# A change to a kernel

A Trainium2 kernel in raw Bass. Each change is traced through the code before it is run; then its result is given, and at the end why.

## The inputs

From the reference program:

~~~python
kernel_name = 'mk_conv_preact_d2_conv_nchw256_r2_3f93f1'
~~~

The reference program's inputs, by name, type and shape:

~~~text
x: float32 [2, 128, 32, 32]
L0_conv_Wq: float32 [8, 16, 16]
L0_conv_bq: float32 [8, 16]
L0_conv_Wk: float32 [8, 16, 16]
L0_conv_bk: float32 [8, 16]
L0_conv_Wv: float32 [8, 16, 16]
L0_conv_bv: float32 [8, 16]
L0_conv_Wp: float32 [8, 16, 16]
L0_conv_bp: float32 [8, 16]
L1_conv_conv_w: float32 [128, 1, 7, 7]
L1_conv_conv_b: float32 [128]
L1_conv_ln_g: float32 [128]
L1_conv_ln_b: float32 [128]
L1_conv_w1: float32 [128, 512]
L1_conv_b1: float32 [512]
L1_conv_w2: float32 [512, 128]
L1_conv_b2: float32 [128]
~~~

## The kernel

This version passes the check below. Parts that the changes do not touch are left out, as marked.

~~~python
from contextlib import ExitStack
import concourse.bass as bass
from concourse import mybir
F32 = mybir.dt.float32
BF16 = mybir.dt.bfloat16
F32R = mybir.dt.float32r
ACT = mybir.ActivationFunctionType
ALU = mybir.AluOpType
AX = mybir.AxisListType
P = 128
B = 2
HEADS, D = 8, 16
SIDE = 32
N = SIDE * SIDE
T = B * HEADS
NT = N // P
HALF = N // 2
PARTS = 2
TERMS = 3
STACK = TERMS * D
ROWS = STACK + PARTS
MAXIMA, VALUES = 64, 0
CELLS = 3
Q_ORDER = (0, 0, 1)
K_ORDER = (0, 1, 0)
SCALE = float(D) ** -0.5
VW = 32
PR = 4
KS = 7
PAD = KS // 2
WIDE = SIDE + 2 * PAD
PADDED = WIDE * WIDE
SHIFTS = 4
CG = P // SHIFTS
GROUPS = P // CG
SPAN = 2
TAPS = GROUPS * KS * SPAN
HID = 4 * P
FC = HID // P
PE_RUNS = (7, 10)
DVE_TAPS = (12, 14)
PE_TAPS = tuple(n // SPAN * KS + n % SPAN * SHIFTS for n in PE_RUNS)
PE_ROWS = tuple(-(-n // SPAN) for n in PE_RUNS)
POOL_TAPS = KS * KS - PE_TAPS[0] - DVE_TAPS[0]
PIECES = ((0, 0, N), (1, 0, HALF), (1, HALF, N))
OUTPUTS = PIECES[:-1] + ((1, HALF, HALF + N // 4), (1, HALF + N // 4, N))
SPLIT = tuple(max(SIDE // 2, SIDE // 2 + n - 1 - PAD) for n in PE_ROWS)
TOP = tuple(n + PAD for n in SPLIT)
GN_EPS = 1e-5
LN_EPS = 1e-6
(C_GROUP, C_WQ, C_WK) = range(0, 3 * P, P)
(V_BQ, V_BK, V_BP, V_CB, V_G, V_B, V_B2, V_B1) = range(3 * P, 3 * P + 8)
C_SOON = V_B1 + FC
(C_WV, C_WP, C_ID, C_CENTRE, C_MEAN, C_ONES, C_MASK) = range(C_SOON, C_SOON + 7 * P, P)
C_TAPS = C_MASK + CG
C_CONV = C_TAPS + TAPS
C_END = C_CONV + KS * KS
SUMS_INSIDE = 2 * (2 * KS - 2)
AHEAD = 2 * NT - 3
LATER = 2
UT_AT = 128
GN_AT = 384
TURN_AT = 4
BANKS = (4, 5, 7)
FINISH = {(HEADS, 6): ("oc", 0), (HEADS + 1, 0): ("oc", 1), (HEADS + 1, 2): ("proj", 0), (HEADS + 1, 6): ("proj", 1),
          (T - 2, 4): ("mean",), (T - 2, 6): ("var",)}
def uses_of_banks():
    uses = []
    for n in range(T * NT):
        t, j = divmod(n, NT)
        uses += [("half", n, c) for c in range(2)]
        if j == TURN_AT:
            uses.append(("turn", t))
        if (t, j) in FINISH:
            uses.append(FINISH[t, j])
    return uses
def cell_of(t):
    return t % CELLS * N
def build(nc, x, wpack, bvrow, ones3, w1, w2, out):
    pad_dram = nc.dram_tensor("pad_dram", (P, PADDED + SHIFTS), F32, kind="Internal").ap()
    uses = uses_of_banks()
    bank_of = {use: BANKS[n % len(BANKS)] for n, use in enumerate(uses)}
    previous = {use: uses[n - len(BANKS)] for n, use in enumerate(uses) if n >= len(BANKS)}
    with ExitStack() as ctx:
        def sb(name, shape, dt=F32):
            return ctx.enter_context(nc.sbuf_tensor(name, shape, dt))
        def sem(name):
            return ctx.enter_context(nc.semaphore(name))
        xs = sb("xs", [P, B, N])
        xn = sb("xn", [P, B, N])
        w = sb("w", [P, C_END])
        bv = sb("bv", [P, 1])
        bout = sb("bout", [P, 1])
        hl = sb("hl", [P, B, 2, PARTS, N], F32R)
        qs = sb("qs", [P, CELLS * N], F32R)
        ks = sb("ks", [P, CELLS * N], F32R)
        minus = sb("minus", [PARTS, N])
        yc2 = sb("yc2", [P, B, N])
        diag = sb("diag", [P, N])
        va = sb("va", [P, T * NT * VW])
        pr = sb("pr", [P, PR, N])
        mx = sb("mx", [P, 2, NT])
        mparts = sb("mparts", [P, 2, PARTS * NT], F32R)
        mrows = sb("mrows", [PARTS * NT, 2, P], F32R)
        u = sb("u", [P, 2, 2 * P])
        us = sb("us", [P, 2, 2 * P])
        rden = sb("rden", [P, 2, 4, 2])
        ot = sb("ot", [P, NT, T * D])
        rowsums = sb("rowsums", [P, SIDE, KS])
        inside = sb("inside", [P, N])
        nshift = sb("nshift", [P, B])
        oc = sb("oc", [P, B, N])
        x1 = xs
        xpad = sb("xpad", [P, PADDED + SHIFTS])
        xr = sb("xr", [P, GROUPS, PADDED + SHIFTS])
        wt = sb("wt", [P, TAPS, CG])
        gn_tiles = [[sb(f"gn{k}_{n}", [P, m]) for n, m in (("stats", 12), ("chan", 2), ("dev", 1), ("spread", 1),
                                                           ("vareps", 1), ("rstd", 1), ("mean", 1))]
                    for k in range(2 * B)]
        variance = sb("variance", [P, len(PIECES), N // 4])
        vareps = sb("vareps", [P, len(PIECES), NT])
        rstd = sb("rstd", [P, len(PIECES), NT])
        zeros = sb("zeros", [P, NT])
        power = sb("power", [P, NT])
        loaded = sb("loaded", [P, 1])
        warm = sb("warm", [P, HALF], BF16)
        b1s = sb("b1s", [P, FC])
        w1s = sb("w1s", [P, HID])
        w1g = sb("w1g", [P, HID])
        w2s = sb("w2s", [P, FC, P])
        ps = ctx.enter_context(nc.psum_tensor("ps", [P, 8, HALF], F32))
        sm = [ps[:, 2 * i:2 * i + 2, :].rearrange("p a n -> p (a n)") for i in range(2)]
        st = [ps[:, b, :] for b in (4, 5)]
        pv = ps[:, 6, :]
        mi = ps[:, 7, :]
        def bank(*use):
            return ps[:, bank_of[use], :]
        def mt_of(s):
            return (bank("turn", s - 1) if s else mi)[0:PARTS * NT, 0:P]
        def ut_of(t):
            return (bank("turn", t + 1) if t + 1 < T else mi)[:, UT_AT:UT_AT + 2 * P]
        def otp_of(t):
            return (us[:, t % 2, :] if t < T - 2 else ut_of(t)).rearrange("p (k q v) -> p q k v", q=4, v=VW)
        halves = [hl[:, b, :, :, :].rearrange("p i r n -> p (i r n)").bitcast(F32) for b in range(B)]
        spare = halves[1]
        acc = [spare[:, b * N:(b + 1) * N] for b in range(B)]
        acc_pool = halves[0][:, 0:N]
        product = halves[0][:, N:2 * N]
        y = [xn[:, b, :] for b in range(B)]
        yc = [yc2[:, b, :] for b in range(B)]
        sq = y
        yn = yc2
        hid = [halves[0].rearrange("p (f n) -> p f n", f=FC), pr]
        fin = [oc[:, b, :] for b in range(B)]
        lower = ps[:, 4:6, :].rearrange("p a n -> p (a n)")
        upper = ps[:, 6:8, :].rearrange("p a n -> p (a n)")
        projected = [sm, [upper, lower]]
        conv_out = sm[0]
        centred = sm[1]
        mlp_out = lower
        lnb = mi[:, GN_AT + 4 * B + 1:GN_AT + 4 * B + 1 + FC]
        def var_out(k):
            return sm[0][:, 0:quarter(k)] if k == 0 else pv[:, P * k:P * k + quarter(k)]
        def scale_out(k):
            return sm[0] if k == 0 else mi
        def quarter(k):
            return (PIECES[k][2] - PIECES[k][1]) // 4
        def tiles(k):
            return (PIECES[k][2] - PIECES[k][1]) // P
        def var_turned(k):
            return sm[0][:, HALF:HALF + NT] if k == 0 else pv[:, 3 * P + NT * k:3 * P + NT * k + tiles(k)]
        out_v = pv[:, 0:2 * P]
        ident = w[:, C_ID:C_ID + P]
        centre = w[:, C_CENTRE:C_CENTRE + P]
        group = w[:, C_GROUP:C_GROUP + P]
        ones = w[:, C_ONES:C_ONES + P]
        def vec(c, n=1):
            return w[:, c:c + n]
        def image(tile):
            return tile.rearrange("p (a c) -> p a c", c=SIDE)
        def window(k, tap):
            _, lo, hi = PIECES[k]
            dy, dx = tap // KS, tap % KS
            return xpad[:, 0:PADDED].rearrange("p (a c) -> p a c", c=WIDE)[
                :, lo // SIDE + dy:hi // SIDE + dy, dx:dx + SIDE]
        def weight(tap):
            return w[:, C_CONV + tap:C_CONV + tap + 1]
        made = {}
        def S(name, b=None):
            full = name if b is None else f"{name}_{b}"
            if full not in made:
                made[full] = sem(full)
            return made[full]
        s_ready = sem("s_ready")
        max_done = sem("max_done")
        m_step = sem("m_step")
        mt_ready = sem("mt_ready")
        mt_done = sem("mt_done")
        s_mrow = [sem(f"s_mrow{r}") for r in range(2)]
        st_ready = sem("st_ready")
        exp_done = sem("exp_done")
        pv_done = sem("pv_done")
        u_ready = sem("u_ready")
        us_ready = sem("us_ready")
        ot_ready = sem("ot_ready")
        rd_ready = sem("rd_ready")
        ot_done = sem("ot_done")
        block = ctx.enter_context(nc.Block())
        def gn_out(n, k):
            where = bank(("mean", "var")[k]) if n == B else mi
            return where[:, GN_AT + 2 * n + k:GN_AT + 2 * n + k + 1]
        def gn_half(v, n, c, source, *arrived):
            v.wait_ge(*arrived)
            nc.vector.bn_stats(gn_tiles[n][0][:, 6 * c:6 * c + 6],
                               source[:, c * HALF:(c + 1) * HALF]).then_inc(S("gn_stats"), 1)
        def gn_aggregate(v, n):
            v.wait_ge(S("gn_stats"), 2 * n + 2)
            nc.vector.bn_aggr(gn_tiles[n][1][:, :], gn_tiles[n][0][:, :]).then_inc(S("gn_chan"), 1)
        def gn_spread(v, n):
            _, chan, dev, spread, _, _, mean = gn_tiles[n]
            v.wait_ge(S("gn_mean"), n + 1)
            v.wait_ge(S("gn_chan"), n + 1)
            nc.vector.tensor_copy(mean[:, :], gn_out(n, 0)).then_inc(S("gn_mean2"), 1)
            v.wait_ge(S("gn_mean2"), n + 1)
            nc.vector.tensor_tensor(dev[:, :], chan[:, 0:1], mean[:, :], ALU.subtract).then_inc(S("gn_dev"), 1)
            v.wait_ge(S("gn_dev"), n + 1)
            nc.vector.scalar_tensor_tensor(out=spread[:, :], in0=dev[:, :], scalar=dev[:, 0:1], in1=chan[:, 1:2],
                                           op0=ALU.mult, op1=ALU.add).then_inc(S("gn_spread"), 1)
        def gn_vareps(v, n):
            v.wait_ge(S("gn_var"), n + 1)
            nc.vector.tensor_scalar(gn_tiles[n][4][:, :], gn_out(n, 1), GN_EPS, None, ALU.add)\
                .then_inc(S("gn_ve"), 1)
        def gn_shift(v, n):
            rs, mean = gn_tiles[n][5:7]
            v.wait_ge(S("gn_rstd"), n + 1)
            nc.vector.tensor_scalar(nshift[:, n - B:n - B + 1], mean[:, 0:1], rs[:, 0:1], -1.0, ALU.mult, ALU.mult)\
                .then_inc(S("gn_shift"), 1)
        def gn_apply(v, n, source, dest, done):
            rs, mean = gn_tiles[n][5:7]
            v.wait_ge(S("gn_rstd"), n + 1)
            nc.vector.tensor_scalar(dest, source, mean[:, 0:1], rs[:, 0:1],
                                    ALU.subtract, ALU.mult).then_inc(done, 1)
        def gn_pe_mean(t, n):
            t.wait_ge(S("gn_chan"), n + 1)
            nc.tensor.matmul(gn_out(n, 0), group, gn_tiles[n][1][:, 0:1], start=True, stop=True)\
                .then_inc(S("gn_mean"), 1)
        def gn_pe_var(t, n):
            t.wait_ge(S("gn_spread"), n + 1)
            nc.tensor.matmul(gn_out(n, 1), group, gn_tiles[n][3][:, :], start=True, stop=True)\
                .then_inc(S("gn_var"), 1)
        def gn_pool(g, n):
            ve, rs = gn_tiles[n][4:6]
            g.wait_ge(S("gn_ve"), n + 1)
            nc.gpsimd.tensor_tensor(rs[:, :], ve[:, :], power[:, 0:1], ALU.pow).then_inc(S("gn_rstd"), 1)
        def stack(queue, i, t, n, blocks=range(TERMS)):
            order, dst = ((Q_ORDER, qs), (K_ORDER, ks))[i]
            queue.wait_ge(S(f"part{i}{n}", t // HEADS), 2 - t // HEADS)
            h = t % HEADS
            for g in blocks:
                if order[g] == n:
                    queue.dma_start(
                        dst[MAXIMA + g * D:MAXIMA + (g + 1) * D, cell_of(t):cell_of(t) + N].bitcast(F32),
                        hl[h * D:(h + 1) * D, t // HEADS, i, n, :].bitcast(F32)).then_inc(S("stack", t), 16)
        def whole_stack(queue, t):
            for n in range(PARTS):
                for i in range(2):
                    stack(queue, i, t, n)
        def second_stack(queue, t):
            queue.wait_ge(S("stack", t), 16 * 2 * TERMS)
            cols = slice(cell_of(t), cell_of(t) + N)
            for side in (qs, ks):
                queue.dma_start(side[VALUES:VALUES + STACK, cols].bitcast(F32),
                                side[MAXIMA:MAXIMA + STACK, cols].bitcast(F32)).then_inc(S("second", t), 16)
        inner = xpad[:, 0:PADDED].rearrange("p (a c) -> p a c", c=WIDE)[:, PAD:PAD + SIDE, PAD:PAD + SIDE]
        def x1_rows(b, lo, hi):
            return (image(x1[:, 0, :]) if b == 0 else inner)[:, lo // SIDE:hi // SIDE, :]
        def ends(b, h):
            return ((0, TOP[b] * WIDE), (TOP[b] * WIDE, (SIDE + PE_ROWS[b] - 1) * WIDE))[h]
        def fill_directly(queue, h, shifts):
            lo, hi = ends(1, h)
            queue.wait_ge(S("xpad", 1), h + 1)
            for half in range(2):
                queue.wait_ge(S(f"conv{half}", 0), 1)
            for s in shifts:
                for g in range(GROUPS):
                    queue.dma_start(xr[s * CG:(s + 1) * CG, g, lo:hi], xpad[g * CG:(g + 1) * CG, lo + s:hi + s])\
                        .then_inc(S(f"rep{h}", 1), 16)
# ... lines 288 to 310 left out
            def row_max(s):
                sp.wait_ge(mt_done, s + 1)
                sp.dma_start(qs[VALUES + STACK:VALUES + ROWS, cell_of(s):cell_of(s) + N].bitcast(F32)
                             .rearrange("r (i p) -> r i p", p=P),
                             mrows[:, s % 2, :].bitcast(F32)).then_inc(s_mrow[s % 2], 16)
            def next_stacks(t):
                if t + 2 < T:
                    sp.wait_ge(s_ready, NT * t)
                    whole_stack(sp, t + 2)
                if t >= 2:
                    sp.wait_ge(st_ready, 2 * NT * (t - 1))
                second_stack(sp, t + 1)
            def send_pad(b, h):
                lo, hi = ends(b, h)
                sp.wait_ge(S("xpad", b), h + 1)
                sp.dma_start(pad_dram[:, lo + h * (SHIFTS - 1):hi + SHIFTS - 1],
                             xpad[:, lo + h * (SHIFTS - 1):hi + SHIFTS - 1]).then_inc(S(f"pad_sent{h}", b), 16)
            def fill(b, h):
                lo, hi = ends(b, h)
                sp.wait_ge(S(f"pad_sent{h}", b), 16)
                for s in range(SHIFTS):
                    sp.dma_start(xr[s * CG:(s + 1) * CG, :, lo:hi],
                                 pad_dram[:, lo + s:hi + s].rearrange("(g c) n -> c g n", c=CG))\
                        .then_inc(S(f"rep{h}", b), 16)
# ... lines 335 to 353 left out
        def _(g):
            nc.gpsimd.memset(power[:, :], -0.5).then_inc(S("power"), 1)
            nc.gpsimd.memset(zeros[:, :], 0.0).then_inc(S("power"), 1)
            nc.gpsimd.memset(warm[:, :], 0.0).then_inc(S("warm"), 1)
            nc.gpsimd.memset(va[:, :], 0.0).then_inc(S("va0"), 1)
            g.wait_ge(S("va0"), 1)
            nc.gpsimd.memset(va[:, :].rearrange("p (t v) -> p t v", v=VW)[:, :, D:D + 1], 1.0).then_inc(S("va0"), 1)
            nc.gpsimd.memset(minus[:, :], -1.0).then_inc(S("minus"), 1)
            g.wait_ge(S("power"), 2)
            gn_pool(g, 0)
            gn_pool(g, 1)
            g.wait_ge(S("w"), 16)
            def split_max(s):
                r = s % 2
                if s >= 2:
                    g.wait_ge(mt_ready, s - 1)
                g.wait_ge(max_done, NT * s + NT)
                high, low = (mparts[:, r, n * NT:(n + 1) * NT] for n in range(PARTS))
                nc.gpsimd.tensor_copy(high, mx[:, r, :]).then_inc(m_step, 1)
                g.wait_ge(m_step, 2 * s + 1)
                nc.gpsimd.tensor_tensor(low, mx[:, r, :], high, ALU.subtract).then_inc(m_step, 1)
            def low_part(i):
                g.wait_ge(S(f"part{i}0", 1), 1)
                g.wait_ge(S(f"copied{i}"), 1)
                nc.gpsimd.tensor_tensor(hl[:, 1, i, 1, :], hl[:, 1, i, 1, :].bitcast(F32), hl[:, 1, i, 0, :].bitcast(F32),
                                        ALU.subtract).then_inc(S(f"part{i}1", 1), 1)
            split_max(0)
            for i in range(2):
                low_part(i)
            split_max(1)
            nc.gpsimd.memset(xpad[:, :], 0.0).then_inc(S("xpad0"), 1)
            nc.gpsimd.tensor_tensor(
                wt[:, :, :], w[:, C_TAPS:C_CONV].rearrange("p (m a) -> p m a", a=1).broadcast_to([P, TAPS, CG]),
                w[:, C_MASK:C_MASK + CG].rearrange("p (a c) -> p a c", a=1).broadcast_to([P, TAPS, CG]),
                ALU.mult).then_inc(S("wt"), 1)
            g.wait_ge(S("w1"), 16)
            nc.gpsimd.tensor_scalar(w1g[:, :], w1s[:, :], vec(V_G), 0.0, ALU.mult, ALU.add).then_inc(S("w1g"), 1)
            def added(out, a, b):
                n = steps[0]
                if n:
                    g.wait_ge(S("inside"), n)
                else:
                    g.wait_ge(S("w"), 16)
                if b is None:
                    nc.gpsimd.tensor_scalar(out, a, 1.0, 0.0, ALU.mult, ALU.add).then_inc(S("inside"), 1)
                else:
                    nc.gpsimd.tensor_tensor(out, a, b, ALU.add).then_inc(S("inside"), 1)
                steps[0] += 1
            def sums_inside(line, tap, spread, middle):
                added(line(0), tap(PAD), tap(PAD + 1))
                for d in range(PAD + 2, KS):
                    added(line(0), line(0), tap(d))
                for i in range(PAD):
                    added(line(i + 1), line(i), tap(PAD - 1 - i))
                added(spread, middle, None)
                added(line(SIDE - 1), tap(0), tap(1))
                for d in range(2, PAD + 1):
                    added(line(SIDE - 1), line(SIDE - 1), tap(d))
                for i in range(PAD - 1):
                    added(line(SIDE - 2 - i), line(SIDE - 1 - i), tap(PAD + 1 + i))
            steps = [0]
            def rows_inside():
                sums_inside(lambda a: rowsums[:, a, :], lambda d: w[:, C_CONV + d * KS:C_CONV + (d + 1) * KS],
                            rowsums[:, PAD + 1:SIDE - PAD, :],
                            rowsums[:, PAD:PAD + 1, :].broadcast_to([P, SIDE - 2 * PAD - 1, KS]))
            def taps_inside():
                sums_inside(lambda c: image(inside)[:, :, c], lambda d: rowsums[:, :, d],
                            image(inside)[:, :, PAD + 1:SIDE - PAD],
                            image(inside)[:, :, PAD:PAD + 1].broadcast_to([P, SIDE, SIDE - 2 * PAD - 1]))
            def pad_image():
                g.wait_ge(S("xpad0"), 1)
                g.wait_ge(S("projected"), 2)
                nc.gpsimd.tensor_tensor(inner, image(xs[:, 0, :]), image(oc[:, 0, :]), ALU.add).then_inc(S("xpad", 0), 2)
                g.wait_ge(S("xpad", 0), 2)
                nc.gpsimd.tensor_copy(image(x1[:, 0, :]), inner).then_inc(S("x1", 0), 1)
            def conv_taps(lo, hi):
                for k in range(lo, hi):
                    tap = PE_TAPS[0] + DVE_TAPS[0] + k
                    if k == 0:
                        g.wait_ge(S("xpad", 0), 2)
                        nc.gpsimd.tensor_scalar(image(acc_pool), window(0, tap), weight(tap), 0.0, ALU.mult, ALU.add)\
                            .then_inc(S("pool_tap"), 1)
                    else:
                        g.wait_ge(S("pool_tap"), k)
                        nc.gpsimd.tensor_scalar(image(product), window(0, tap), weight(tap), 0.0, ALU.mult, ALU.add)\
                            .then_inc(S("pool_product"), 1)
                        g.wait_ge(S("pool_product"), k)
                        nc.gpsimd.tensor_tensor(acc_pool, acc_pool, product, ALU.add).then_inc(S("pool_tap"), 1)
            def ln_pow(k):
                g.wait_ge(S("ln_ve"), k + 1)
                nc.gpsimd.tensor_tensor(rstd[:, k, 0:tiles(k)], vareps[:, k, 0:tiles(k)], power[:, 0:tiles(k)],
                                        ALU.pow).then_inc(S("ln_rstd"), 1)
            split_max(2)
            rows_inside()
            split_max(3)
            taps_inside()
            for s in range(4, HEADS + 4):
                split_max(s)
            pad_image()
            g.wait_ge(S("stack", HEADS - 1), 16 * 2 * TERMS)
            conv_taps(0, 2)
            split_max(T - 4)
            conv_taps(2, 5)
            split_max(T - 3)
            conv_taps(5, 8)
            split_max(T - 2)
            conv_taps(8, 11)
            split_max(T - 1)
            conv_taps(11, POOL_TAPS)
            gn_pool(g, B)
            ln_pow(0)
            gn_pool(g, B + 1)
            ln_pow(1)
            ln_pow(2)
        @block.scalar
        def _(a):
            a.wait_ge(S("power"), 2)
            nc.scalar.activation(loaded[:, :], zeros[:, 0:1], ACT.Exp).then_inc(S("loaded"), 1)
            a.wait_ge(S("w_soon"), 16)
            a.wait_ge(S("va0"), 2)
            def values(b):
                a.wait_ge(S("projv", b), 1)
                for c in range(2):
                    for j in range(4):
                        last = nc.scalar.activation(
                            va[:, :].rearrange("p (t j v) -> p j t v", j=NT, v=VW)
                            [:, 4 * c + j, b * HEADS:(b + 1) * HEADS, 0:D],
                            st[c][:, j * P:(j + 1) * P].rearrange("p (h d) -> p h d", d=D), ACT.Copy)
                last.then_inc(S("va", b), 1)
            def copy_max(s):
                a.wait_ge(mt_ready, s + 1)
                if s >= 2:
                    a.wait_ge(s_mrow[s % 2], 16 * (s // 2))
                nc.scalar.activation(mrows[:, s % 2, :], mt_of(s), ACT.Copy).then_inc(mt_done, 1)
            for i in range(2):
                for c in range(2):
                    a.wait_ge(S(f"proj{i}", 0), c + 1)
                    cols = slice(c * HALF, (c + 1) * HALF)
                    nc.scalar.activation(hl[:, 0, i, 0, cols], sm[i][:, cols], ACT.Identity, bias=vec(V_BQ + i))\
                        .then_inc(S(f"part{i}0", 0), 1)
            stack(nc.scalar, 1, 0, 0, (0,))
            values(0)
            for i in range(2):
                a.wait_ge(S(f"proj{i}", 1), 2)
                nc.scalar.activation(hl[:, 1, i, 0, :], projected[1][i], ACT.Identity, bias=vec(V_BQ + i))\
                    .then_inc(S(f"part{i}0", 1), 1)
                nc.scalar.activation(hl[:, 1, i, 1, :].bitcast(F32), projected[1][i], ACT.Identity, bias=vec(V_BQ + i))\
                    .then_inc(S(f"copied{i}"), 1)
            copy_max(0)
            values(1)
            def copy_u(t):
                a.wait_ge(pv_done, NT * t + NT)
                if t >= 2:
                    a.wait_ge(ot_ready, t - 1)
                nc.scalar.activation(u[:, t % 2, :], out_v, ACT.Copy).then_inc(u_ready, 1)
            def head(t, also={}):
                for j in range(NT):
                    n = NT * t + j
                    for c in range(2):
                        a.wait_ge(st_ready, 2 * n + c + 1)
                        if c == 0 and n >= PR:
                            a.wait_ge(pv_done, n - PR + 1)
                        nc.scalar.activation(pr[:, n % PR, c * HALF:(c + 1) * HALF], bank("half", n, c), ACT.Exp,
                                             scale=SCALE).then_inc(exp_done, 1)
                    if j == LATER - 1 and t:
                        copy_u(t - 1)
                    if j == TURN_AT and t + 1 < T:
                        copy_max(t + 1)
                        if t:
                            copy_turned(t - 1)
                    if j in also:
                        also[j]()
            def copy_turned(t):
                if t >= 2:
                    a.wait_ge(ot_done, t - 1)
                nc.scalar.activation(us[:, t % 2, :], ut_of(t), ACT.Copy).then_inc(us_ready, 1)
            def copy_oc(c):
                a.wait_ge(S("ot_T", 0), c + 1)
                nc.scalar.activation(oc[:, 0, c * HALF:(c + 1) * HALF], bank("oc", c), ACT.Copy).then_inc(S("oc", 0), 1)
            def copy_proj(c):
                a.wait_ge(S("bout"), 1)
                a.wait_ge(S("projp", 0), c + 1)
                nc.scalar.activation(oc[:, 0, c * HALF:(c + 1) * HALF], bank("proj", c), ACT.Identity, bias=bout[:, 0:1])\
                    .then_inc(S("projected"), 1)
            def border(b):
                rs, mean = gn_tiles[B + b][5:7]
                a.wait_ge(S("gn_shift"), b + 1)
                a.wait_ge(S("inside"), SUMS_INSIDE)
                if b:
                    a.wait_ge(S("scale"), 1)
                nc.scalar.activation(diag[:, :], inside[:, :], ACT.Identity, bias=vec(V_CB), scale=nshift[:, b:b + 1])\
                    .then_inc(S("border"), 1)
            def ln_square(k):
                b, lo, hi = PIECES[k]
                a.wait_ge(S("centred"), k + 1)
                nc.scalar.activation(sq[b][:, lo:hi], centred[:, lo:hi], ACT.Square).then_inc(S("sq"), 1)
            def ln_centred(k):
                b, lo, hi = PIECES[k]
                nc.scalar.activation(yc[b][:, lo:hi], centred[:, lo:hi], ACT.Copy).then_inc(S("yc"), 1)
            also = {HEADS: {6: lambda: copy_oc(0)}, HEADS + 1: {0: lambda: copy_oc(1), 2: lambda: copy_proj(0), 6: lambda: copy_proj(1)},
                    T - 2: {6: lambda: border(0)}, T - 1: {4: lambda: ln_square(0)}}
            for t in range(T):
                head(t, also.get(t, {}))
            def gelus(k, first=0, end=FC):
                b, lo, hi = PIECES[k]
                for f in range(first, end):
                    a.wait_ge(S("hid"), FC * k + f + 1)
                    a.wait_ge(S("b1"), 1)
                    nc.scalar.activation(hid[b][:, f, lo:hi], sm[f % 2][:, lo:hi], ACT.Gelu,
                                         bias=b1s[:, f:f + 1]).then_inc(S("gelu"), 1)
            copy_u(T - 1)
            ln_centred(0)
            a.wait_ge(S("ot_T", 1), 1)
            nc.scalar.activation(oc[:, 1, 0:HALF], lower[:, 0:HALF], ACT.Copy).then_inc(S("oc", 1), 1)
            gelus(0)
            a.wait_ge(S("rep0", 1), 16 * SHIFTS * GROUPS)
            fill_directly(nc.scalar, 1, range(SHIFTS // 2, SHIFTS))
            border(1)
            ln_square(1)
            ln_centred(1)
            gelus(1, 0, 2)
            ln_square(2)
            ln_centred(2)
            gelus(1, 2)
            gelus(2)
        @block.vector
        def _(v):
            def low_part(i, c):
                v.wait_ge(S(f"part{i}0", 0), c + 1)
                cols = slice(c * HALF, (c + 1) * HALF)
                nc.vector.scalar_tensor_tensor(out=hl[:, 0, i, 1, cols], in0=sm[i][:, cols], scalar=vec(V_BQ + i),
                                               in1=hl[:, 0, i, 0, cols].bitcast(F32), op0=ALU.add, op1=ALU.subtract)\
                    .then_inc(S(f"part{i}1", 0), 1)
            for c in range(2):
                gn_half(v, 0, c, xs[:, 0, :], S(f"x_half{c}"), 16)
            gn_aggregate(v, 0)
            gn_spread(v, 0)
            gn_vareps(v, 0)
            gn_apply(v, 0, xs[:, 0, :], xn[:, 0, :], S("xn", 0))
            for c in range(2):
                gn_half(v, 1, c, xs[:, 1, :], S("x_1"), 16)
            gn_aggregate(v, 1)
            v.wait_ge(S("w_soon"), 16)
            low_part(0, 0)
            gn_spread(v, 1)
            low_part(0, 1)
            low_part(1, 0)
            gn_vareps(v, 1)
            low_part(1, 1)
            gn_apply(v, 1, xs[:, 1, :], xn[:, 1, :], S("xn", 1))
            v.wait_ge(S("value_bias"), 1)
            nc.vector.tensor_tensor(bout[:, :], mi[:, GN_AT + 4 * B:GN_AT + 4 * B + 1], vec(V_BP), ALU.add)\
                .then_inc(S("bout"), 1)
            v.wait_ge(S("lnb"), 1)
            nc.vector.tensor_tensor(b1s[:, :], lnb, vec(V_B1, FC), ALU.add).then_inc(S("b1"), 1)
            def maxima(s, i):
                v.wait_ge(s_ready, NT * s + (i + 1))
                if i == 0 and s >= 2:
                    v.wait_ge(m_step, 2 * s - 2)
                nc.vector.tensor_reduce(mx[:, s % 2, i:i + 1], sm[(NT * s + i) % 2], AX.X, ALU.max).then_inc(max_done, 1)
            def normalise(t):
                r = t % 2
                if t < T - 2:
                    v.wait_ge(us_ready, t + 1)
                else:
                    v.wait_ge(ot_ready, t + 1)
                nc.vector.reciprocal(rden[:, r, :, :], otp_of(t)[:, :, :, D]).then_inc(rd_ready, 1)
                v.wait_ge(rd_ready, t + 1)
                nc.vector.tensor_tensor(
                    ot[:, :, t * D:(t + 1) * D].rearrange("p (q k) d -> p q k d", k=2),
                    otp_of(t)[:, :, :, 0:D],
                    rden[:, r, :, :].rearrange("p q (k a) -> p q k a", a=1).broadcast_to([P, 4, 2, D]), ALU.mult).then_inc(ot_done, 1)
            def head(t, also={}):
                for j in range(NT):
                    maxima(*divmod(NT * t + j + AHEAD, NT))
                    if j == TURN_AT and t:
                        normalise(t - 1)
                    if j in also:
                        also[j]()
            def conv_taps(k, lo, hi=None):
                b, first, end = PIECES[k]
                before = DVE_TAPS[b] * (k - b)
                sums = image(acc[b][:, first:end])
                for n in range(lo, DVE_TAPS[b] if hi is None else min(hi, DVE_TAPS[b])):
                    tap = PE_TAPS[b] + n
                    if n == 0:
                        v.wait_ge(S("xpad", b), 2)
                        if b == 0:
                            v.wait_ge(S("stack", T - 1), 16 * 2 * TERMS)
                        nc.vector.tensor_scalar(sums, window(k, tap), weight(tap), 0.0, ALU.mult, ALU.add)\
                            .then_inc(S("dve_tap", b), 1)
                    else:
                        v.wait_ge(S("dve_tap", b), before + n)
                        nc.vector.scalar_tensor_tensor(out=sums, in0=window(k, tap), scalar=weight(tap), in1=sums,
                                                       op0=ALU.mult, op1=ALU.add).then_inc(S("dve_tap", b), 1)
            def conv_sum(k):
                b, lo, hi = PIECES[k]
                rs = gn_tiles[B + b][5][:, 0:1]
                v.wait_ge(S("dve_tap", b), DVE_TAPS[b] * (k - b + 1))
                if b == 0:
                    v.wait_ge(S("pool_tap"), POOL_TAPS)
                    nc.vector.tensor_tensor(acc[0], acc[0], acc_pool, ALU.add).then_inc(S("acc"), 1)
                    v.wait_ge(S("acc"), 1)
                v.wait_ge(S("border"), b + 1)
                nc.vector.scalar_tensor_tensor(out=acc[b][:, lo:hi], in0=acc[b][:, lo:hi], scalar=rs, in1=diag[:, lo:hi],
                                               op0=ALU.mult, op1=ALU.add).then_inc(S("scaled"), 1)
                v.wait_ge(S("scaled"), k + 1)
                v.wait_ge(S(f"conv{lo // HALF}", b), 1)
                v.wait_ge(S(f"conv{hi // HALF - 1}", b), 1)
                nc.vector.scalar_tensor_tensor(out=y[b][:, lo:hi], in0=conv_out[:, lo:hi], scalar=rs, in1=acc[b][:, lo:hi],
                                               op0=ALU.mult, op1=ALU.add).then_inc(S("y"), 1)
            def ln_copy(k):
                v.wait_ge(S("ln_var"), k + 1)
                nc.vector.tensor_copy(variance[:, k, 0:quarter(k)], var_out(k)).then_inc(S("ln_row"), 1)
            def ln_eps(k):
                v.wait_ge(S("ln_turned"), k + 1)
                nc.vector.tensor_scalar(vareps[:, k, 0:tiles(k)], var_turned(k), LN_EPS, None, ALU.add)\
                    .then_inc(S("ln_ve"), 1)
            def ln_diag(k):
                v.wait_ge(S("ln_rstd"), k + 1)
                if k:
                    v.wait_ge(S("scale"), k)
                nc.vector.tensor_tensor(
                    diag[:, 0:tiles(k) * P].rearrange("p (i c) -> p i c", c=P),
                    ident.rearrange("p (a c) -> p a c", a=1).broadcast_to([P, tiles(k), P]),
                    rstd[:, k, 0:tiles(k)].rearrange("p (i a) -> p i a", a=1).broadcast_to([P, tiles(k), P]), ALU.mult)\
                    .then_inc(S("diag"), 1)
            def ln_apply(k):
                b, lo, hi = PIECES[k]
                v.wait_ge(S("scale"), k + 1)
                v.wait_ge(S("yc"), k + 1)
                nc.vector.tensor_tensor(yn[:, b, lo:hi], yc[b][:, lo:hi], scale_out(k)[:, 0:hi - lo], ALU.mult)\
                    .then_inc(S("yn"), 1)
            def output(k):
                for b, lo, hi in OUTPUTS[k:] if k == len(PIECES) - 1 else OUTPUTS[k:k + 1]:
                    v.wait_ge(S("mlp"), k + 1)
                    nc.vector.scalar_tensor_tensor(out=image(fin[b][:, lo:hi]), in0=image(mlp_out[:, lo:hi]),
                                                   scalar=vec(V_B2), in1=x1_rows(b, lo, hi),
                                                   op0=ALU.add, op1=ALU.add).then_inc(S("fin"), 1)
            def residual_padded(c):
                lo, hi = (0, SPLIT[1] * SIDE) if c == 0 else (SPLIT[1] * SIDE, N)
                if c == 0:
                    v.wait_ge(S("pool_tap"), POOL_TAPS)
                    v.wait_ge(S("dve_tap", 0), DVE_TAPS[0])
                    for h in range(2):
                        v.wait_ge(S(f"pad_sent{h}", 0), 16)
                    v.wait_ge(S("projp", 1), 2)
                nc.vector.scalar_tensor_tensor(out=inner[:, lo // SIDE:hi // SIDE, :], in0=image(lower[:, lo:hi]),
                                               scalar=bout[:, 0:1], in1=image(xs[:, 1, lo:hi]),
                                               op0=ALU.add, op1=ALU.add).then_inc(S("xpad", 1), 1)
            for k in range(AHEAD):
                maxima(*divmod(k, NT))
            for t in range(T - 2):
                head(t)
            for k in range(NT * (T - 2) + AHEAD, NT * T):
                maxima(*divmod(k, NT))
            for c in range(2):
                gn_half(v, B, c, x1[:, 0, :], S("x1", 0), 1)
            gn_aggregate(v, B)
            conv_taps(0, 0, 2)
            normalise(T - 3)
            conv_taps(0, 2, 4)
            gn_spread(v, B)
            conv_taps(0, 4, 5)
            conv_taps(0, 5, 8)
            gn_vareps(v, B)
            conv_taps(0, 8, 10)
            gn_shift(v, B)
            conv_taps(0, 10)
            conv_sum(0)
            normalise(T - 2)
            ln_copy(0)
            ln_eps(0)
            ln_diag(0)
            normalise(T - 1)
            ln_apply(0)
            v.wait_ge(S("ot_T", 1), 2)
            nc.vector.tensor_copy(oc[:, 1, HALF:N], lower[:, HALF:N]).then_inc(S("oc_low"), 1)
            for c in range(2):
                residual_padded(c)
            for c in range(2):
                v.wait_ge(S("xpad", 1), 2)
                nc.vector.bn_stats(gn_tiles[B + 1][0][:, 6 * c:6 * c + 6],
                                   inner[:, c * SIDE // 2:(c + 1) * SIDE // 2, :]).then_inc(S("gn_stats"), 1)
            gn_aggregate(v, B + 1)
            conv_taps(1, 0, 4)
            gn_spread(v, B + 1)
            conv_taps(1, 4, 8)
            gn_vareps(v, B + 1)
            conv_taps(1, 8, 10)
            gn_shift(v, B + 1)
            conv_taps(1, 10)
            conv_taps(2, 0, 2)
            output(0)
            conv_taps(2, 2, 7)
            conv_sum(1)
            conv_taps(2, 7, 9)
            ln_copy(1)
            conv_taps(2, 9, 10)
            ln_eps(1)
            conv_taps(2, 10, 13)
# ... lines 755 to 765 left out
        def _(t_):
            def project(b, i, lo=0, hi=2):
                t_.wait_ge(S("xn", b), 1)
                if b:
                    t_.wait_ge(*((S("va", 0), 1) if i else (S("bout"), 1)))
                for c in range(lo, hi):
                    last = nc.tensor.matmul(projected[b][i][:, c * HALF:(c + 1) * HALF], vec(C_WQ + i * P, P),
                                            xn[:, b, c * HALF:(c + 1) * HALF], start=True, stop=True)
                    last.then_inc(S(f"proj{i}", b), 1)
            def project_v(b, lo, hi):
                t_.wait_ge(S("w"), 16)
                if b:
                    t_.wait_ge(S("copied1"), 1)
                for j in range(lo, hi):
                    o = st[j // 4][:, (j % 4) * P:(j % 4 + 1) * P]
                    last = nc.tensor.matmul(o, xn[:, b, j * P:(j + 1) * P], vec(C_WV, P), start=True, stop=True)
                if hi == NT:
                    last.then_inc(S("projv", b), 1)
            def value_bias():
                t_.wait_ge(S("bv"), 16)
                t_.wait_ge(S("w"), 16)
                t_.wait_ge(S("gn_ve"), B)
                nc.tensor.matmul(mi[:, GN_AT + 4 * B:GN_AT + 4 * B + 1], vec(C_WP, P), bv[:, :], start=True, stop=True)\
                    .then_inc(S("value_bias"), 1)
            def first_bias():
                t_.wait_ge(S("w1"), 16)
                t_.wait_ge(S("gn_ve"), B)
                for f in range(FC):
                    last = nc.tensor.matmul(lnb[:, f:f + 1], w1s[:, f * P:(f + 1) * P], vec(V_B), start=True, stop=True)
                last.then_inc(S("lnb"), 1)
            def keep_busy(n, where=pv):
                for _ in range(n):
                    nc.tensor.matmul(where, warm[:, 0:P], warm[:, :], start=True, stop=True)
# ... lines 799 to 828 left out
            def free(*use):
# ... lines 830 to 843 left out
                elif kind == "proj":
                    t_.wait_ge(S("projected"), of[0] + 1)
                elif kind == "mean":
                    t_.wait_ge(S("gn_mean2"), B + 1)
                elif kind == "var":
                    t_.wait_ge(S("gn_ve"), B + 1)
            def turn_max(s):
                t_.wait_ge(m_step, 2 * s + 2)
                nc.tensor.transpose(mt_of(s), mparts[:, s % 2, :].bitcast(F32), ident).then_inc(mt_ready, 1)
            def turn_u(t):
                t_.wait_ge(u_ready, t + 1)
                for i in range(2):
                    last = nc.tensor.transpose(ut_of(t)[:, i * P:(i + 1) * P], u[:, t % 2, i * P:(i + 1) * P], ident)
                last.then_inc(ot_ready, 1)
            def scores_t(n, c):
                t, j = divmod(n, NT)
                free("half", n, c)
                if j == 0 and c == 0:
                    t_.wait_ge(S("second", t), 32)
                    t_.wait_ge(s_mrow[t % 2], 16 * (t // 2 + 1))
                rows = slice(VALUES, VALUES + ROWS)
                nc.tensor.matmul(bank("half", n, c), ks[rows, cell_of(t) + j * P:cell_of(t) + (j + 1) * P],
                                 qs[rows, cell_of(t) + c * HALF:cell_of(t) + (c + 1) * HALF],
                                 start=True, stop=True).then_inc(st_ready, 1)
            def times_v(n):
                t, j = divmod(n, NT)
                if j == 0 and t:
                    t_.wait_ge(u_ready, t)
                t_.wait_ge(exp_done, 2 * n + 2)
                for q in range(4):
                    last = nc.tensor.matmul(out_v[q * VW:(q + 1) * VW, :], va[:, n * VW:(n + 1) * VW],
                                            pr[:, n % PR, 2 * P * q:2 * P * (q + 1)],
                                            start=(j == 0), stop=(j == NT - 1))
                last.then_inc(pv_done, 1)
            def both_scores(n):
                for c in range(2):
                    scores_t(n, c)
                    if n + AHEAD < NT * T:
                        scores(n + AHEAD, c)
            def head(t, also=()):
                for j in range(NT):
                    n = NT * t + j
                    both_scores(n)
                    if j == TURN_AT:
                        free("turn", t)
                        if t:
                            turn_u(t - 1)
                        if t + 1 < T:
                            turn_max(t + 1)
                    if n < LATER:
                        keep_busy(2)
                    if (t, j) in FINISH:
                        finish(*FINISH[t, j])
                    if n >= LATER:
                        times_v(n - LATER)
                    for at, function, *arguments in also:
                        if at == j:
                            function(*arguments)
            def finish(kind, *of):
# ... lines 903 to 908 left out
                elif kind == "proj":
                    t_.wait_ge(S("oc", 0), of[0] + 1)
                    nc.tensor.matmul(bank("proj", *of), vec(C_WP, P), oc[:, 0, of[0] * HALF:(of[0] + 1) * HALF],
                                     start=True, stop=True).then_inc(S("projp", 0), 1)
                elif kind == "mean":
                    gn_pe_mean(t_, B)
                elif kind == "var":
                    gn_pe_var(t_, B)
            for i in range(2):
                t_.wait_ge(S(f"part{i}1", 0), 2)
            keep_busy(3, sm[0][:, 0:HALF])
            for k in range(AHEAD):
                for c in range(2):
                    scores(k, c)
# ... lines 923 to 954 left out
            def banks(k):
                _, lo, hi = PIECES[k]
                return [slice(c, c + HALF) for c in range(lo, hi, HALF)]
            def centre_out(k):
                b = PIECES[k][0]
                t_.wait_ge(S("y"), k + 1)
                t_.wait_ge(S("b1"), 1)
                for cols in banks(k):
                    last = nc.tensor.matmul(centred[:, cols], centre, y[b][:, cols], start=True, stop=True)
                last.then_inc(S("centred"), 1)
            def ln_var(k):
                b, lo, _ = PIECES[k]
                t_.wait_ge(S("sq"), k + 1)
                if k == 2:
                    t_.wait_ge(S("ln_ve"), 2)
                for q in range(4):
                    last = nc.tensor.matmul(var_out(k)[q * VW:(q + 1) * VW, :], w[:, C_MEAN:C_MEAN + VW],
                                            sq[b][:, lo + q * quarter(k):lo + (q + 1) * quarter(k)],
                                            start=True, stop=True)
                last.then_inc(S("ln_var"), 1)
            def ln_turn(k):
                t_.wait_ge(S("ln_row"), k + 1)
                for n in range(quarter(k) // P):
                    last = nc.tensor.matmul(var_turned(k).rearrange("p (q n) -> p q n", n=quarter(k) // P)[:, :, n],
                                            variance[:, k, n * P:(n + 1) * P], ident[:, 0:P:VW],
                                            start=True, stop=True)
                last.then_inc(S("ln_turned"), 1)
            def ln_scale(k):
                t_.wait_ge(S("diag"), k + 1)
                if k:
                    t_.wait_ge(S("yn"), k)
                for c in range(len(banks(k))):
                    last = nc.tensor.matmul(scale_out(k)[:, c * HALF:(c + 1) * HALF], ones,
                                            diag[:, c * HALF:(c + 1) * HALF], start=True, stop=True)
                last.then_inc(S("scale"), 1)
# ... lines 990 to 1071 left out
def kernel(**inputs):
# ... lines 1073 to 1075 left out
    def get(name):
        return np.ascontiguousarray(inputs[name])
    def heads_on_diagonal(m):
        full = np.zeros((P, P), m.dtype)
        for h in range(HEADS):
            full[h * D:(h + 1) * D, h * D:(h + 1) * D] = m[h].T
        return full
# ... lines 1083 to 1086 left out
    mask = np.tile(np.eye(CG, dtype=f32), (SHIFTS, 1))
# ... lines 1088 to 1109 left out
    args = [nc.dram_tensor(n, a.shape, mybir.dt.from_np(a.dtype), kind="ExternalInput").ap()
            for n, a in arrays.items()]
    out = nc.dram_tensor("out", (B, P, N), F32, kind="ExternalOutput").ap()
# ... lines 1113 to 1116 left out
~~~

## The check

Each version is built for the chip and then run in the instruction-level simulator with its race detector on. The run must end, and the outputs must be finite and agree with the reference within bounds. A version can fail by a data race, a semaphore race, a deadlock, NaN or inf, wrong values, a read of memory that it has not written, or a refusal by the build. The simulator fills memory that was never written with NaN and refuses most reads of bytes that still belong to an earlier tile.

## Change 1, to the kernel above

~~~diff
--- before.py
+++ after.py
@@ -56,11 +56,11 @@
 C_CONV = C_TAPS + TAPS
 C_END = C_CONV + KS * KS
 SUMS_INSIDE = 2 * (2 * KS - 2)
-AHEAD = 2 * NT - 3
+AHEAD = 2 * NT - 4
 LATER = 2
 UT_AT = 128
 GN_AT = 384
-TURN_AT = 4
+TURN_AT = 5
 BANKS = (4, 5, 7)
 FINISH = {(HEADS, 6): ("oc", 0), (HEADS + 1, 0): ("oc", 1), (HEADS + 1, 2): ("proj", 0), (HEADS + 1, 6): ("proj", 1),
           (T - 2, 4): ("mean",), (T - 2, 6): ("var",)}
~~~

### Trace

1. The diff, hunk by hunk.
- `AHEAD` goes from 13 to 12. It sets the lead of `scores(n + AHEAD, c)` on the tensor queue, the index in `maxima(...)` on the vector queue, and the prologue length. It touches `sm` (PSUM banks 0 to 3), `mx`, `s_ready` and `max_done`.
- `TURN_AT` goes from 4 to 5. It moves `("turn", t)` in `uses_of_banks()`, so the rotation over banks 4, 5, 7 changes. It also moves `turn_u`/`turn_max` on the tensor queue, `copy_max`/`copy_turned` on scalar and `normalise` on vector.
- `FINISH` is unchanged, with `(T - 2, 4): ("mean",)` and `(T - 2, 6): ("var",)`.

2. `AHEAD`, vector side. The prologue covers k = 0..11. Trip t=0, j=0 does maximum 12; middle trip t=7, j=0 does 68; last trip t=13, j=7 does 104+7+12 = 123. The tail `range(NT * (T - 2) + AHEAD, NT * T)` is 124..127. All 128 maxima are done once. On the tensor side, `if n + AHEAD < NT * T` issues 12..127, the last at n=115, which is (T-2, j=3). The counts agree.

3. Does `turn_max(t + 1)` still find its maxima? `t_.wait_ge(m_step, 2 * s + 2)` needs `max_done` at 8(t+1)+8, so scores through 8t+15. At j=5 scores through 8t+5+12 = 8t+17 have been issued, and before the change 8t+4+13 gave the same number. This closes.

4. Bank rotation. `bank_of` cycles over three banks, and `previous[use]` is the use three places earlier. In an ordinary head the sequence near the turn is h4c0, h4c1, h5c0, h5c1, turn, h6c0, so turn takes over the bank of h4c1. That use is released by the exponential of n=8t+4, which ACT performs before its own j=5 work. Ordinary heads close on that.

5. Does a `FINISH` use now fall next to a turn? Head T-2 = 14 has mean at j=4. The old order was h3c0, h3c1, h4c0, h4c1, turn, mean, h5c0, so the turn's predecessor was h3c1. The new order is h4c0, h4c1, mean, h5c0, h5c1, turn. Three places before turn is mean, so `previous[("turn", 14)]` is `("mean",)` and both share one bank. Turn must now wait until mean's result has been read.

6. Who releases mean? The `free` arm shown is `elif kind == "mean": t_.wait_ge(S("gn_mean2"), B + 1)`, that is 3. Part of `free` is left out, including the line that takes the kind from the previous use, but the printed arms wait on the reader of an earlier use. `gn_mean2` rises only in `gn_spread`, by `tensor_copy(mean[:, :], gn_out(n, 0)).then_inc(S("gn_mean2"), 1)`. Calls n=0 and n=1 bring it to 2, and only `gn_spread(v, B)` brings it to 3.

7. Can the vector queue reach `gn_spread(v, B)`? Its order is `gn_aggregate(v, B)`, `conv_taps(0, 0, 2)`, `normalise(T - 3)`, `conv_taps(0, 2, 4)`, `gn_spread(v, B)`. For t=13 < T-2, `normalise` does `v.wait_ge(us_ready, t + 1)`, that is 14. `us_ready` reaches 14 by `copy_turned(13)`, which ACT issues in head 14 at j=5, after `copy_max(15)`.

8. What do those need? `copy_max(15)` waits for `mt_ready` at 16, from `turn_max(15)`. `copy_turned(13)` reads `ut_of(13)`, which is `bank("turn", 14)`, written by `turn_u(13)`. On the tensor queue at t=14, j=5 the order is `free("turn", t)`, `turn_u(t - 1)`, `turn_max(t + 1)`. Both producers stand behind the `free` of step 6.

9. The cycle: tensor waits for `gn_mean2` ≥ 3; vector would raise it after `normalise(13)`; that waits for `us_ready` ≥ 14; scalar raises it after `copy_max(15)`; that waits for `mt_ready` ≥ 16; tensor raises it after the blocked wait. Could an earlier item on the tensor queue escape? Sequencer waits on one queue are met in program order, so nothing behind passes. In the old order `turn_u(13)` and `turn_max(15)` came before mean was written, and the first use waiting on mean was h6c0, so no ring existed.

10. Remaining places. Mean itself at (14, 4) needs `gn_chan` 3, after maximum 127, whose scores went out at (14, 3); this is reachable. At T-1, `normalise(T - 2)` needs `turn_u(14)` at j=5; the placement of the layer-norm calls in that head is left out, and the ring is met earlier.

11. The ring in head 14 is independent of timing: every schedule reaches it. A race over the mean bank would arise only if the wait were absent, yet the wait is printed. The forecast is a deadlock in head 14, with the tensor queue stopped at the turn's bank release.

Verdict before the run: it deadlocks (chance of passing: 3 in 100).

### Result

The version deadlocked.

~~~text
DeadlockException: Deadlock detected!
simulate(): machine quiescent with 14 timeline(s) still parked — deadlock:
  Core 0: PE waits for DVE, DVE waits for ACT, ACT waits for PE.
  Core 0: PE is stuck at I-3765 (EventSemaphore, just before kernel.py:856): gn_mean2 (Sem221) is 2 and must be >= 3. DVE I-1855 (TensorCopy, kernel.py:223) would add 1, but comes 5 instructions after I-1846, where DVE is stuck; 1 more instruction would add to it.
  Core 0: DVE is stuck at I-1846 (Reciprocal, kernel.py:620): us_ready (Sem111) is 13 and must be >= 14. ACT I-1340 (Activation, kernel.py:529) 
~~~

## Trying a fix

Step 9's ring: PE waits at gn_mean2 2 for 3, DVE at us_ready 13 for 14; the message is cut at ACT I-1340. TURN_AT = 5 set it off. Moving mean to j=5 restores turn before mean; no other FINISH entry precedes a turn by three uses.

~~~diff
--- before.py
+++ after.py
@@ -64,5 +64,5 @@
 BANKS = (4, 5, 7)
 FINISH = {(HEADS, 6): ("oc", 0), (HEADS + 1, 0): ("oc", 1), (HEADS + 1, 2): ("proj", 0), (HEADS + 1, 6): ("proj", 1),
-          (T - 2, 4): ("mean",), (T - 2, 6): ("var",)}
+          (T - 2, 5): ("mean",), (T - 2, 6): ("var",)}
 def uses_of_banks():
     uses = []
~~~

In head 14 the turn now follows h4c1, and mean follows h5c0. The use that inherits mean's bank is var, which needs gn_spread 3 anyway, later than gn_mean2 3. Use counts stay equal. The risk is head 15: turn_u(14) now runs at j=5, and a left-out ln_turn(0) placed at j=4 would wait on normalise(14) behind it. That placement seems unlikely. Chance of passing: 80 in 100.

The patched version passed the check.

The pass confirms that the ring in head 14 is gone with `TURN_AT` 5 and `AHEAD` 12 kept; the patched version was not run on a chip. The patch cures the fault. It gives up issuing mean one `j` earlier. The forecast's worry about `ln_turn(0)` was a guess at left-out lines, and the pass shows no deadlock there. Calling `gn_spread(v, B)` before `normalise(T - 3)` is another place to mend, not run.

## Why change 1 failed

The rule comes from the code: over `BANKS` a bank's next user waits for the reader of the use three places earlier, so that reader may not depend on work queued behind the new user. Before the change the turn came ahead of mean in head 14 and took the bank of h3c1; h6c0 was the use that waited on mean. A chip would hang too, since the Trainium skill's page on hangs lists unsatisfiable semaphore waits as a cause.

The trace in hindsight. Step 5 decided it by rebuilding the rotation, and steps 6 to 9 closed the ring; these hold. Steps 6 and 9 relied on left-out lines of `free` for the kind being taken from the previous use, and the message, which has PE stuck on mean's semaphore, settles that. Step 10 left the layer-norm placement in head T-1 open; the patched version keeps `TURN_AT` 5 and `AHEAD` 12 and passes, so that placement does not fail the check.

To carry over. When a change moves a use within a shared bank rotation, list the new order in the ordinary head and in every head that has an extra use, and check that neither the reader releasing the earlier use nor anything that must run before it, such as an instruction ahead of it on its own queue, waits on work queued behind the new user.
